# Splitting the source-index load and its digit decomposition into a short head and a remainder in the tables stage, with the fp32 widening moved to other engines and places

A Trainium2 kernel in raw Bass, reviewed for correctness before it was run.

## The reference

~~~python
import numpy as np
import jax
import jax.numpy as jnp
def _softmax(x, axis=-1):
    return jax.nn.softmax(x, axis=axis)
def _gelu(x):
    return jax.nn.gelu(x, approximate=True)
def _silu(x):
    return jax.nn.silu(x)
def _sigmoid(x):
    return jax.nn.sigmoid(x)
def _layernorm(x, axis=-1, eps=1e-05):
    m = jnp.mean(x, axis=axis, keepdims=True)
    v = jnp.var(x, axis=axis, keepdims=True)
    return (x - m) / jnp.sqrt(v + eps)
def _scatter_add(tgt, idx, src, axis=0):
    return tgt.at[idx].add(src)
def _segment_sum(src, seg, n):
    return jax.ops.segment_sum(src, seg, n)
kernel_name = 'mk_gnn_resnorm_d1_gnn_r8_e929a3'
def setup_inputs(seed: int=0):
    np.random.seed(seed)
    _w = jnp.asarray
    def _rec_inputs():
        import jax
        import jax.numpy as jnp
        _gk = jax.random.key(seed)
        x = -0.000202 + 1 * jax.random.normal(jax.random.fold_in(_gk, 1), (12500, 64), jnp.float32)
        _s = jax.random.randint(jax.random.fold_in(_gk, 2), (200000,), 0, 12500, jnp.int32)
        _d = jax.random.randint(jax.random.fold_in(_gk, 3), (200000,), 0, 12500, jnp.int32)
        _loop = jnp.arange(12500, dtype=jnp.int32)
        src = jnp.concatenate([_s, _d, _loop])
        dst = jnp.concatenate([_d, _s, _loop])
        _o = jnp.argsort(dst, stable=True)
        src = src[_o]
        dst = dst[_o]
        edge_attr_18 = 0.000175535 + 1.00015 * jax.random.normal(jax.random.fold_in(_gk, 11), (412500, 18), jnp.float32)
        return (x, src, dst, edge_attr_18)
    x, src, dst, edge_attr_18 = _rec_inputs()
    def _L0_gnn_setup():
        import jax, jax.numpy as jnp
        import numpy as np
        N = 12500
        E = 200000
        DIM = 64
        H = 4
        D = 8
        DH = D * H
        VD = DIM // H
        RPE_IN = 18
        key = jax.random.key(seed)
        ks = jax.random.split(key, 12)
        x = jax.random.normal(ks[0], (N, DIM), dtype=jnp.float32)
        edge_index = jax.random.randint(ks[1], (2, E), 0, N, dtype=jnp.int64)
        edge_attr = jax.random.normal(ks[2], (E, RPE_IN), dtype=jnp.float32)
        sc = lambda fan_in: 1.0 / np.sqrt(fan_in)
        qkv_w = jax.random.uniform(ks[3], (DIM, 2 * DH + DIM), jnp.float32, -sc(DIM), sc(DIM))
        qkv_b = jax.random.uniform(ks[4], (2 * DH + DIM,), jnp.float32, -sc(DIM), sc(DIM))
        k_rpe_w = jax.random.uniform(ks[5], (RPE_IN, DH), jnp.float32, -sc(RPE_IN), sc(RPE_IN))
        k_rpe_b = jax.random.uniform(ks[6], (DH,), jnp.float32, -sc(RPE_IN), sc(RPE_IN))
        q_rpe_w = jax.random.uniform(ks[7], (RPE_IN, DH), jnp.float32, -sc(RPE_IN), sc(RPE_IN))
        q_rpe_b = jax.random.uniform(ks[8], (DH,), jnp.float32, -sc(RPE_IN), sc(RPE_IN))
        v_rpe_w = jax.random.uniform(ks[9], (RPE_IN, DIM), jnp.float32, -sc(RPE_IN), sc(RPE_IN))
        v_rpe_b = jax.random.uniform(ks[10], (DIM,), jnp.float32, -sc(RPE_IN), sc(RPE_IN))
        return {'x': x, 'edge_index': edge_index, 'edge_attr': edge_attr, 'qkv_w': qkv_w, 'qkv_b': qkv_b, 'k_rpe_w': k_rpe_w, 'k_rpe_b': k_rpe_b, 'q_rpe_w': q_rpe_w, 'q_rpe_b': q_rpe_b, 'v_rpe_w': v_rpe_w, 'v_rpe_b': v_rpe_b}
    _L0_gnn_all = _L0_gnn_setup()
    _L0_gnn_in = {k: v for k, v in _L0_gnn_all.items() if k in ('qkv_w', 'qkv_b', 'k_rpe_w', 'k_rpe_b', 'q_rpe_w', 'q_rpe_b', 'v_rpe_w', 'v_rpe_b')}
    del _L0_gnn_all
    return {'x': x, 'src': src, 'dst': dst, 'edge_attr_18': edge_attr_18, 'L0_gnn_qkv_w': _L0_gnn_in['qkv_w'], 'L0_gnn_qkv_b': _L0_gnn_in['qkv_b'], 'L0_gnn_k_rpe_w': _L0_gnn_in['k_rpe_w'], 'L0_gnn_k_rpe_b': _L0_gnn_in['k_rpe_b'], 'L0_gnn_q_rpe_w': _L0_gnn_in['q_rpe_w'], 'L0_gnn_q_rpe_b': _L0_gnn_in['q_rpe_b'], 'L0_gnn_v_rpe_w': _L0_gnn_in['v_rpe_w'], 'L0_gnn_v_rpe_b': _L0_gnn_in['v_rpe_b']}
def reference(x, src, dst, edge_attr_18, L0_gnn_qkv_w, L0_gnn_qkv_b, L0_gnn_k_rpe_w, L0_gnn_k_rpe_b, L0_gnn_q_rpe_w, L0_gnn_q_rpe_b, L0_gnn_v_rpe_w, L0_gnn_v_rpe_b):
    import jax
    import jax.numpy as jnp
    def _L0_gnn_ref(x, edge_index, edge_attr, qkv_w, qkv_b, k_rpe_w, k_rpe_b, q_rpe_w, q_rpe_b, v_rpe_w, v_rpe_b):
        import jax, jax.numpy as jnp
        import numpy as np
        N = 12500
        E = 200000
        DIM = 64
        H = 4
        D = 8
        DH = D * H
        VD = DIM // H
        RPE_IN = 18
        n = x.shape[0]
        e = edge_index.shape[1]
        qkv = x @ qkv_w + qkv_b
        q = qkv[:, :DH].reshape(n, H, D)
        k = qkv[:, DH:2 * DH].reshape(n, H, D)
        v = qkv[:, 2 * DH:].reshape(n, H, VD)
        s = edge_index[0]
        t = edge_index[1]
        scale = jnp.float32(D) ** (-0.5)
        qe = q[s] * scale
        qe = qe + (edge_attr @ q_rpe_w + q_rpe_b).reshape(e, H, D)
        ke = k[t] + (edge_attr @ k_rpe_w + k_rpe_b).reshape(e, H, D)
        ve = v[t] + (edge_attr @ v_rpe_w + v_rpe_b).reshape(e, H, VD)
        compat = jnp.einsum('ehd,ehd->eh', qe, ke)
        m = jax.ops.segment_max(compat, s, num_segments=n)
        ex = jnp.exp(compat - m[s])
        den = jax.ops.segment_sum(ex, s, num_segments=n)
        attn = ex / (den[s] + 1e-16)
        msg = (ve * attn[..., None]).reshape(e, DIM)
        out = jax.ops.segment_sum(msg, s, num_segments=n)
        return out
    edge_index = jnp.stack([src, dst])
    x = _layernorm(x + _L0_gnn_ref(x, edge_index, edge_attr_18, L0_gnn_qkv_w, L0_gnn_qkv_b, L0_gnn_k_rpe_w, L0_gnn_k_rpe_b, L0_gnn_q_rpe_w, L0_gnn_q_rpe_b, L0_gnn_v_rpe_w, L0_gnn_v_rpe_b), axis=-1)
    return x
_drawn_inputs = setup_inputs
def setup_inputs(seed=0):
    import zlib
    import numpy as np
    out = dict(_drawn_inputs(seed))
    spreads = {}
    factors = {}
    for name, (base, spread) in spreads.items():
        noise = np.random.default_rng([zlib.crc32(name.encode()), seed]).standard_normal(out[name].shape)
        drawn = base * np.exp(spread * noise) if base else spread * noise
        out[name] = jnp.asarray(drawn.astype(out[name].dtype))
    for name, factor in factors.items():
        out[name] = (out[name] * factor).astype(out[name].dtype)
    return out
~~~

## The kernel before

This version passed the check below.

Parts that the change does not touch are left out, as marked.

~~~python
import math
from contextlib import ExitStack
import numpy as np
import concourse.bass as bass
from concourse import mybir
F32 = mybir.dt.float32
BF16 = mybir.dt.bfloat16
I16 = mybir.dt.int16
I32 = mybir.dt.int32
ALU = mybir.AluOpType
ACT = mybir.ActivationFunctionType
AX = mybir.AxisListType
P = 128
N, E = 12500, 412500
DIM, H, D = 64, 4, 8
DH, VD = H * D, DIM // H
ATTR = 18
NB = math.ceil(N / P)
NN = NB * P
CT = 4
CE = CT * P
NU = 8
NS = 4
NCH = math.ceil(E / (CE * NU)) * NU
EP = NCH * CE
NT = NCH * CT
KV = DH + DIM
REC = KV + H
K0, V0 = H, H + DH
ROW = 104
WP = 101
WG = NCH // WP
WIN = 32
K_ROWS = WIN + ATTR + 1
FEAT = KV + DH
BIG = 1.0e30
S0 = 56
SP = 16
SUM = 4
RB = 4
GN = 14
SX = 16
RROWS = EP + S0 + SX
XG = 7
assert WP * WG == NCH and NCH % NU == 0 and NB % (2 * XG) == 0 and NT % 32 == 0
def row_of(v):
    return v.rearrange("(a n) -> a n", a=1)
def gnn_kernel(nc, x, xT, src_lin, src_tiles, dst_lin, dst_tiles, attr, qkv_w, qkv_b, k_rpe_w, k_rpe_b,
               q_rpe_w, q_rpe_b, v_rpe_w, v_rpe_b, out):
    id_dram = nc.dram_tensor("id_dram", (NCH, 3, CE), I16, kind="Internal").ap()
    win_dram = nc.dram_tensor("win_dram", (NCH,), I32, kind="Internal").ap()
    over_dram = nc.dram_tensor("over_dram", (NCH,), F32, kind="Internal").ap()
    kv_dram = nc.dram_tensor("kv_dram", (NN, KV), F32, kind="Internal").ap()
    rec_dram = nc.dram_tensor("rec_dram", (RROWS, ROW), F32, kind="Internal").ap()
    with ExitStack() as keep:
        def kept(name, shape, dt=F32):
            return keep.enter_context(nc.sbuf_tensor(name, shape, dt))
        T = dict(
            iota_row=kept("iota_row", [P, P], BF16),
            iota_f=kept("iota_f", [P, P]),
            iota_p=kept("iota_p", [P, 1]),
            ident=kept("ident", [P, P]),
            later=kept("later", [P, P]),
            q_tab=kept("q_tab", [P, NB, DH]),
            base=kept("base", [P, NB]),
            deg=kept("deg", [P, NB]),
            w_attr=kept("w_attr", [P, FEAT]),
            y=kept("y", [P, NB, DIM]),
            more=kept("more", [1, NB], I32),
            win_row=kept("win_row", [1, NCH], I32),
            flag=kept("flag", [1, 1], I32),
        )
        digits = keep.enter_context(ExitStack())
        T["lo_f"] = digits.enter_context(nc.sbuf_tensor("lo_f", [P, NT], F32))
        T["hi_f"] = digits.enter_context(nc.sbuf_tensor("hi_f", [P, NT], F32))
        T["src_f"] = digits.enter_context(nc.sbuf_tensor("src_f", [P, NT], F32))
        tables_stage(nc, T, xT, src_lin, src_tiles, dst_lin, qkv_w, qkv_b, k_rpe_w, k_rpe_b,
                     q_rpe_w, q_rpe_b, v_rpe_w, v_rpe_b, id_dram, win_dram, over_dram, kv_dram,
                     rec_dram)
        sort_stage(nc, T, x, attr, dst_tiles, id_dram, kv_dram, rec_dram)
        digits.close()
        attend_stage(nc, T, rec_dram, out)
def tables_stage(nc, T, xT, src_lin, src_tiles, dst_lin, qkv_w, qkv_b, k_rpe_w, k_rpe_b,
                 q_rpe_w, q_rpe_b, v_rpe_w, v_rpe_b, id_dram, win_dram, over_dram, kv_dram,
                 rec_dram):
    iota_row, iota_f, iota_p, ident, later = (T[k] for k in ("iota_row", "iota_f", "iota_p", "ident", "later"))
    lo_f, hi_f, src_f, q_tab = (T[k] for k in ("lo_f", "hi_f", "src_f", "q_tab"))
    base, deg, w_attr = (T[k] for k in ("base", "deg", "w_attr"))
    win_row, flag = T["win_row"], T["flag"]
    GT, PAIRS, NG = 16, 8, 2
    SIGNS = 6
    HPAIRS = (GT - SIGNS) // 2
    GROUPS = NT // GT
    NXG = NB // XG
    with ExitStack() as ctx:
        def sb(name, shape, dt=F32):
            return ctx.enter_context(nc.sbuf_tensor(name, shape, dt))
        def sem(name):
            return ctx.enter_context(nc.semaphore(name))
        iota_i = sb("iota_i", [P, P], I32)
        iota_pi = sb("iota_pi", [P, 1], I32)
        src_i = sb("src_i", [P, NT], I32)
        dig_i = sb("dig_i", [P, NT], I32)
        lo_w = sb("lo_w", [P, NT], BF16)
        hi_w = sb("hi_w", [P, NT], BF16)
        srcl_i = sb("srcl_i", [WP, WG, CE], I32)
        lo_lin = sb("lo_lin", [WP, WG, CE], I16)
        src_lin16 = sb("src_lin16", [WP, WG, CE], I16)
        dst_l = sb("dst_l", [WP, WG, CE], I32)
        dst_loc = sb("dst_loc", [WP, WG, CE], I16)
        win_f = sb("win_f", [WP, WG])
        win_i = sb("win_i", [WP, WG], I32)
        over = sb("over", [WP, WG])
        over_row = sb("over_row", [1, NCH])
        flag_f = sb("flag_f", [1, 1])
        ones = sb("ones", [P, NB])
        incl = sb("incl", [P, NB])
        row_base = sb("row_base", [P, 1])
        value = sb("value", [P, P, 2], BF16)
        h_lo = [sb(f"h_lo{i}", [P, PAIRS, P, 2], BF16) for i in range(NG)]
        h_hi = [sb(f"h_hi{i}", [P, HPAIRS, NB, 2], BF16) for i in range(NG)]
        s_hi = [sb(f"s_hi{i}", [P, SIGNS, NB + 1], BF16) for i in range(NG)]
        cols_half = sb("cols_half", [P, NB + 1])
        signs = sb("signs", [P, NB + 1])
        zeros = sb("zeros", [P, P], BF16)
        w_qkv = sb("w_qkv", [DIM + 1, 2 * DH + DIM])
        xt = [sb(f"xt{i}", [DIM + 1, XG * P]) for i in range(2)]
        spare = T["y"][:, :, :].rearrange("p b f -> p (b f)")
        kvt = [spare[:, i * XG * KV:(i + 1) * XG * KV].rearrange("p (b f) -> p b f", b=XG) for i in range(2)]
        tail = sb("tail", [S0 + SX, ROW])
        ps_hist = ctx.enter_context(nc.psum_tensor("ps_hist", [P, 512], F32))
        ps_sign = ctx.enter_context(nc.psum_tensor("ps_sign", [P, 512], F32))
        ps_half = ctx.enter_context(nc.psum_tensor("ps_half", [P, 512], F32))
        ps_row = ctx.enter_context(nc.psum_tensor("ps_row", [P, 512], F32))
        ps_x = [ctx.enter_context(nc.psum_tensor(f"ps_x{i}", [P, 8, P], F32)) for i in range(2)]
        src_in, srcl_in, dst_in = sem("src_in"), sem("srcl_in"), sem("dst_in")
        w_zero, w_in, wq_in, x_ones = sem("w_zero"), sem("w_in"), sem("wq_in"), sem("x_ones")
        iotas, consts, diag = sem("iotas"), sem("consts"), sem("diag")
        steps = sem("steps")
        lo_made, lo_out = sem("lo_made"), sem("lo_out")
        loc_made, loc_out = sem("loc_made"), sem("loc_out")
        win_made, win_out, win_in, flag_made = sem("win_made"), sem("win_out"), sem("win_in"), sem("flag_made")
        narrowed, widened = sem("narrowed"), sem("widened")
        one_rows, tallied = sem("one_rows"), sem("tallied")
        half_made, half_copied, hi_signs = sem("half_made"), sem("half_copied"), sem("hi_signs")
        sums_made, rows_summed = sem("sums_made"), sem("rows_summed")
        tail_zero, tail_out = sem("tail_zero"), sem("tail_out")
        x_in = [sem(f"x_in{i}") for i in range(2)]
        x_done, q_read = sem("x_done"), sem("q_read")
        kv_made = sem("kv_made")
        kv_out = [sem(f"kv_out{i}") for i in range(2)]
        n_w = 6
        row_parts = ((0, WP // 32 * 32), (WP // 32 * 32, WP))
        block = ctx.enter_context(nc.Block())
        @block.sync
        def _(sp):
            sp.dma_start(src_i[:, :], src_tiles).then_inc(src_in, 16)
            sp.dma_start(w_qkv[0:DIM, :], qkv_w).then_inc(wq_in, 16)
            sp.dma_start(w_qkv[DIM:DIM + 1, :], row_of(qkv_b)).then_inc(wq_in, 16)
            sp.wait_ge(x_ones, 2)
            for i in range(2):
                sp.dma_start(xt[i][0:DIM, :], xT[:, i * XG * P:(i + 1) * XG * P]).then_inc(x_in[i], 16)
            for linear, rows, arrived in ((dst_lin, dst_l, dst_in), (src_lin, srcl_i, srcl_in)):
                linear = linear.rearrange("(p g e) -> p g e", p=WP, g=WG)
                for p0, p1 in row_parts:
                    sp.dma_start(rows[p0:p1, :, :], linear[p0:p1, :, :]).then_inc(arrived, 16)
            sp.wait_ge(w_zero, 1)
            for c, w, b in ((0, k_rpe_w, k_rpe_b), (DH, v_rpe_w, v_rpe_b), (KV, q_rpe_w, q_rpe_b)):
                n = w.shape[1]
                sp.dma_start(w_attr[WIN:WIN + ATTR, c:c + n], w).then_inc(w_in, 16)
                sp.dma_start(w_attr[K_ROWS - 1:K_ROWS, c:c + n], row_of(b)).then_inc(w_in, 16)
            sp.wait_ge(win_made, 2)
            sp.dma_start(win_dram.rearrange("(p g) -> p g", p=WP), win_i[:, :]).then_inc(win_out, 16)
            sp.dma_start(over_dram.rearrange("(p g) -> p g", p=WP), over[:, :]).then_inc(win_out, 16)
            sp.wait_ge(loc_made, WG)
            ids = id_dram.rearrange("(p g) k e -> p g k e", p=WP)
            for p0, p1 in row_parts:
                sp.dma_start(ids[p0:p1, :, 2, :], dst_loc[p0:p1, :, :]).then_inc(loc_out, 16)
            sp.wait_ge(win_out, 32)
            sp.dma_start(win_row[:, :], row_of(win_dram)).then_inc(win_in, 16)
            sp.dma_start(over_row[:, :], row_of(over_dram)).then_inc(win_in, 16)
            sp.wait_ge(lo_made, 2)
            for p0, p1 in row_parts:
                sp.dma_start(ids[p0:p1, :, 0, :], lo_lin[p0:p1, :, :]).then_inc(lo_out, 16)
                sp.dma_start(ids[p0:p1, :, 1, :], src_lin16[p0:p1, :, :]).then_inc(lo_out, 16)
            sp.wait_ge(tail_zero, 1)
            sp.dma_start(rec_dram[EP:RROWS, :], tail[:, :]).then_inc(tail_out, 16)
            def table_out(g, i):
                sp.wait_ge(kv_made, g + 1)
                sp.dma_start(kv_dram[bass.ds(g * XG * P, XG * P), :].rearrange("(b p) f -> p b f", p=P),
                             kvt[i][:, :, :]).then_inc(kv_out[i], 16)
            with sp.Fori(0, NXG // 2 - 1) as it:
                for i in range(2):
                    sp.wait_ge(x_done, 2 * it + i + 1)
                    sp.dma_start(xt[i][0:DIM, :], xT[:, bass.ds((2 * it + 2 + i) * XG * P, XG * P)]).then_inc(x_in[i], 16)
                    table_out(2 * it + i, i)
            for i in range(2):
                table_out(NXG - 2 + i, i)
            for i in range(2):
                sp.wait_ge(kv_out[i], 16 + 16 * (NXG // 2))
            sp.wait_ge(tail_out, 16)
            sp.wait_ge(lo_out, 64)
            sp.wait_ge(loc_out, 32)
            sp.wait_ge(win_in, 32)
            sp.wait_ge(w_in, 16 * n_w)
        @block.gpsimd
        def _(pool):
            pool.iota(iota_i[:, :], pattern=[[1, P]], base=0, channel_multiplier=0).then_inc(iotas, 1)
            pool.iota(iota_pi[:, :], pattern=[[0, 1]], base=0, channel_multiplier=1).then_inc(iotas, 1)
            pool.memset(ident[:, :], 0.0).then_inc(diag, 1)
            pool.memset(later[:, :], 1.0).then_inc(diag, 1)
            pool.wait_ge(diag, 2)
            pool.affine_select(out=ident[:, :], in_=ident[:, :], compare_op=ALU.not_equal, fill=1.0,
                               base=0, pattern=[[-1, P]], channel_multiplier=1).then_inc(diag, 1)
            pool.affine_select(out=later[:, :], in_=later[:, :], compare_op=ALU.is_gt, fill=0.0,
                               base=0, pattern=[[1, P]], channel_multiplier=-1).then_inc(diag, 1)
            pool.memset(tail[:, :], 0.0).then_inc(tail_zero, 1)
            pool.wait_ge(diag, 4)
        @block.vector
        def _(dve):
            n = 0
            def step(ins):
                nonlocal n
                n += 1
                ins.then_inc(steps, 1)
                dve.wait_ge(steps, n)
            dve.memset(xt[0][DIM:DIM + 1, :], 1.0).then_inc(x_ones, 1)
            dve.memset(xt[1][DIM:DIM + 1, :], 1.0).then_inc(x_ones, 1)
            dve.memset(w_attr[:, :], 0.0).then_inc(w_zero, 1)
            dve.memset(zeros[:, :], 0.0).then_inc(consts, 1)
            dve.memset(ones[:, :], 1.0).then_inc(consts, 1)
            dve.wait_ge(iotas, 2)
            dve.tensor_copy(iota_row[:, :], iota_i[:, :]).then_inc(consts, 1)
            dve.tensor_copy(iota_f[:, :], iota_i[:, :]).then_inc(consts, 1)
            dve.tensor_copy(iota_p[:, :], iota_pi[:, :]).then_inc(consts, 1)
            dve.wait_ge(consts, 5)
            dve.tensor_single_scalar(cols_half[:, :], iota_f[:, 0:NB + 1], -0.5, ALU.add).then_inc(half_made, 1)
            step(dve.tensor_copy(value[:, :, :], iota_row[:, :].unsqueeze(2).broadcast_to((P, P, 2))))
            dve.wait_ge(src_in, 16)
            step(dve.tensor_single_scalar(dig_i[:, :], src_i[:, :], P - 1, ALU.bitwise_and))
            dve.tensor_copy(lo_w[:, :], dig_i[:, :]).then_inc(narrowed, 1)
            dve.wait_ge(narrowed, 1)
            step(dve.tensor_single_scalar(dig_i[:, :], src_i[:, :], 7, ALU.arith_shift_right))
            dve.tensor_copy(hi_w[:, :], dig_i[:, :]).then_inc(narrowed, 1)
            dve.wait_ge(narrowed, 2)
            dve.tensor_copy(src_f[:, :], src_i[:, :]).then_inc(narrowed, 1)
            def one_hots(g, i):
                def tiles(t, pairs, n):
                    return t[:, bass.ds(GT * g, 2 * pairs)].rearrange("p (k a t) -> p k a t", a=1, t=2).broadcast_to((P, pairs, n, 2))
                dve.wait_ge(tallied, g + 1)
                dve.tensor_tensor(h_lo[i][:, :, :, :], value[:, :, :].unsqueeze(1).broadcast_to((P, PAIRS, P, 2)), tiles(lo_w, PAIRS, P),
                                  ALU.is_equal)
                dve.tensor_tensor(h_hi[i][:, :, :, :], value[:, 0:NB, :].unsqueeze(1).broadcast_to((P, HPAIRS, NB, 2)), tiles(hi_w, HPAIRS, NB),
                                  ALU.is_equal).then_inc(one_rows, 1)
            FIRST = 12
            with dve.Fori(0, FIRST // NG) as it:
                for i in range(NG):
                    one_hots(NG * it + i, i)
            dve.wait_ge(dst_in, 32)
            step(dve.tensor_reduce(win_f[:, :], dst_l[:, :, :], AX.X, ALU.min))
            step(dve.tensor_single_scalar(win_f[:, :], win_f[:, :], float(NN - WIN), ALU.min))
            step(dve.tensor_reduce(over[:, :], dst_l[:, :, :], AX.X, ALU.max))
            step(dve.tensor_single_scalar(over[:, :], over[:, :], float(N - 1), ALU.min))
            dve.tensor_copy(win_i[:, :], win_f[:, :]).then_inc(win_made, 1)
            dve.tensor_sub(over[:, :], over[:, :], win_f[:, :]).then_inc(win_made, 1)
            for g in range(WG):
                dve.tensor_scalar(dst_loc[:, g, :], dst_l[:, g, :], win_f[:, g:g + 1], None,
                                  ALU.subtract).then_inc(loc_made, 1)
            dve.wait_ge(srcl_in, 32)
            dve.wait_ge(loc_made, WG)
            step(dve.tensor_single_scalar(dst_l[:, :, :], srcl_i[:, :, :], P - 1, ALU.bitwise_and))
            dve.tensor_copy(lo_lin[:, :, :], dst_l[:, :, :]).then_inc(lo_made, 1)
            dve.tensor_copy(src_lin16[:, :, :], srcl_i[:, :, :]).then_inc(lo_made, 1)
            with dve.Fori(FIRST // NG, GROUPS // NG - 1) as it:
                for i in range(NG):
                    one_hots(NG * it + i, i)
            dve.wait_ge(win_in, 32)
            step(dve.reduce_max(flag_f[:, :], over_row[:, :], AX.X))
            step(dve.tensor_single_scalar(flag_f[:, :], flag_f[:, :], float(WIN), ALU.is_ge))
            dve.tensor_copy(flag[:, :], flag_f[:, :]).then_inc(flag_made, 1)
            for g in range(GROUPS - NG, GROUPS):
                one_hots(g, g % NG)
            dve.wait_ge(tallied, NG + GROUPS)
            step(dve.tensor_copy(signs[:, :], ps_sign[:, 0:NB + 1]))
            step(dve.tensor_sub(signs[:, 0:NB], signs[:, 0:NB], signs[:, 1:NB + 1]))
            step(dve.scalar_tensor_tensor(deg[:, :], signs[:, 0:NB], 0.5, ps_hist[:, 0:NB], ALU.mult, ALU.add))
            step(dve.tensor_tensor_scan(incl[:, :], ones[:, :], deg[:, :], 0.0, ALU.mult, ALU.add))
            sums = dve.tensor_sub(incl[:, 0:NB - 1], incl[:, 0:NB - 1], deg[:, 0:NB - 1])
            sums.then_inc(sums_made, 1)
            dve.wait_ge(sums_made, 1)
            dve.wait_ge(rows_summed, 1)
            step(dve.tensor_copy(row_base[:, :], ps_row[:, 0:1]))
            step(dve.tensor_sub(incl[:, NB - 1:NB], incl[:, NB - 1:NB], deg[:, NB - 1:NB]))
            step(dve.tensor_scalar(base[:, :], incl[:, :], row_base[:, 0:1], None, ALU.add))
            dve.wait_ge(loc_made, WG)
            dve.wait_ge(flag_made, 1)
            dve.wait_ge(lo_made, 2)
            dve.wait_ge(narrowed, 3)
        @block.tensor
        def _(pe):
            pe.sem_inc(tallied, NG)
            pe.wait_ge(consts, 5)
            for ps in (ps_hist, ps_sign):
                nc.tensor.matmul(ps[:, 0:NB + 1], zeros[:, :], zeros[:, 0:NB + 1], start=True, stop=False,
                                 skip_group_check=True)
            def tally(g, i):
                pe.wait_ge(one_rows, g + 1)
                for k in range(GT - SIGNS):
                    nc.tensor.matmul(ps_hist[:, 0:NB], h_lo[i][:, k // 2, :, k % 2], h_hi[i][:, k // 2, :, k % 2],
                                     start=False, stop=False, skip_group_check=True)
                pe.wait_ge(hi_signs, g + 1)
                for k in range(GT - SIGNS, GT):
                    last = nc.tensor.matmul(ps_sign[:, 0:NB + 1], h_lo[i][:, k // 2, :, k % 2], s_hi[i][:, k - (GT - SIGNS), :],
                                            start=False, stop=False, skip_group_check=True)
                last.then_inc(tallied, 1)
            pe.wait_ge(wq_in, 32)
            with pe.Fori(0, NXG // 2) as it:
                for i in range(2):
                    for b in range(XG):
                        tally(2 * XG * it + XG * i + b, (XG * i + b) % NG)
                        if b == 0:
                            pe.wait_ge(x_in[i], 16 * it + 16)
                            pe.wait_ge(q_read, 2 * it + i + 1)
                        last = nc.tensor.matmul(ps_x[i][:, b, :], xt[i][:, b * P:(b + 1) * P], w_qkv[:, :],
                                                start=True, stop=True)
                    last.then_inc(x_done, 1)
            with pe.Fori(NB // NG, GROUPS // NG) as it:
                for i in range(NG):
                    tally(NG * it + i, i)
            pe.wait_ge(sums_made, 1)
            pe.wait_ge(diag, 4)
            nc.tensor.matmul(ps_row[:, 0:1], later[:, :], incl[:, NB - 1:NB], start=True,
                             stop=True).then_inc(rows_summed, 1)
        @block.scalar
        def _(act):
            act.sem_inc(q_read, 2)
            for i in range(2):
                act.sem_inc(kv_out[i], 16)
            act.wait_ge(narrowed, 2)
            act.activation(lo_f[:, :], lo_w[:, :], ACT.Copy).then_inc(widened, 1)
            act.activation(hi_f[:, :], hi_w[:, :], ACT.Copy).then_inc(widened, 1)
            act.wait_ge(half_made, 1)
            act.activation(ps_half[:, 0:NB + 1], cols_half[:, :], ACT.Copy).then_inc(half_copied, 1)
            act.wait_ge(half_copied, 1)
            act.wait_ge(widened, 2)
            def higher(g, i):
                act.wait_ge(tallied, g + 1)
                for k in range(SIGNS):
                    last = act.activation(s_hi[i][:, k, :], ps_half[:, 0:NB + 1], ACT.Sign, scale=-1.0,
                                          bias=hi_f[:, bass.ds(GT * g + GT - SIGNS + k, 1)])
                last.then_inc(hi_signs, 1)
            def tables(xg, i, turn):
                act.wait_ge(x_done, xg + 1)
                act.wait_ge(kv_out[i], 16 * turn + 16)
                act.activation(kvt[i][:, :, :], ps_x[i][:, 0:XG, DH:DH + KV], ACT.Copy).then_inc(kv_made, 1)
                act.activation(q_tab[:, bass.ds(xg * XG, XG), :], ps_x[i][:, 0:XG, 0:DH], ACT.Copy,
                               scale=float(D) ** -0.5).then_inc(q_read, 1)
            def groups_of(xg, i, turn, before):
                for b in range(XG):
                    higher(XG * xg + b, (XG * i + b) % NG)
                    if b == 1 and before:
                        tables(xg - 1, (i - 1) % 2, turn + (i - 1) // 2)
            groups_of(0, 0, 0, False)
            with act.Fori(0, NXG // 2 - 1) as it:
                groups_of(2 * it + 1, 1, it, True)
                groups_of(2 * it + 2, 0, it + 1, True)
            groups_of(NXG - 1, 1, NXG // 2 - 1, True)
            with act.Fori(NB // NG, NB // NG + 1) as it:
                for i in range(NG):
                    higher(NG * it + i, i)
            tables(NXG - 1, 1, NXG // 2 - 1)
            with act.Fori(NB // NG + 1, GROUPS // NG) as it:
                for i in range(NG):
                    higher(NG * it + i, i)
def sort_stage(nc, T, x, attr, dst_tiles, id_dram, kv_dram, rec_dram):
    iota_p, ident, later = (T[k] for k in ("iota_p", "ident", "later"))
    lo_f, hi_f, src_f, base, w_attr, win_row, flag = (T[k] for k in ("lo_f", "hi_f", "src_f", "base", "w_attr", "win_row", "flag"))
    deg, y, more = (T[k] for k in ("deg", "y", "more"))
    with ExitStack() as ctx:
        def sb(name, shape, dt=F32):
            return ctx.enter_context(nc.sbuf_tensor(name, shape, dt))
        def sem(name):
            return ctx.enter_context(nc.semaphore(name))
        dst_i = sb("dst_i", [P, NT], I32)
        ids_b = [sb(f"ids_b{c}", [P, 3, CE], I16) for c in range(NU)]
        edge_in = [sb(f"edge_in{c}", [P, CE]) for c in range(NU)]
        w_in = [sb(f"w_in{c}", [P, FEAT]) for c in range(NU)]
        kvg = [sb(f"kvg{c}", [P, CT, KV]) for c in range(NS)]
        dst_x = [sb(f"dst_x{c}", [P, CT], I32) for c in range(NU)]
        lo_hotT = [sb(f"lo_hotT{c}", [P, CE]) for c in range(NS)]
        lo_hot = [sb(f"lo_hot{c}", [P, CT, P], BF16) for c in range(NU)]
        hi_hot = [sb(f"hi_hot{c}", [P, CT, NB], BF16) for c in range(NU)]
        free_rec = [sb(f"free_rec{i}", [P, NB]) for i in range(2)]
        picked = [sb(f"picked{c}", [P, CT, NB]) for c in range(NS)]
        matches = [sb(f"matches{c}", [P, CT * (CT + 1) // 2 * P], BF16) for c in range(NS)]
        more_dram = nc.dram_tensor("more_dram", (NB,), I32, kind="Internal").ap()
        most = sb("most", [NB, 1])
        more_i = sb("more_i", [NB, 1], I32)
        minus_p = sb("minus_p", [P, 1])
        ident_b = sb("ident_b", [P, P], BF16)
        ones_b = sb("ones_b", [P, P], BF16)
        number_b = sb("number_b", [P, P], BF16)
        later_b = sb("later_b", [P, P], BF16)
        one = sb("one", [P, 1])
        rank = [sb(f"rank{c}", [P, CT]) for c in range(NU)]
        first = [sb(f"first{c}", [P, CT]) for c in range(NU)]
        place_i = [sb(f"place_i{c}", [P, CT], I32) for c in range(NU)]
        recs = [sb(f"recs{c}", [P, CT, REC + DH]) for c in range(NU)]
        qk = [sb(f"qk{i}", [P, CT, DH]) for i in range(NS)]
        def pb(name, shape):
            return ctx.enter_context(nc.psum_tensor(name, shape, F32))
        ps_const = ctx.enter_context(nc.psum_tensor("ps_const", [P, 8, P], BF16))
        ps_cnt = pb("ps_cnt", [P, 512])
        ps_feat = [pb(f"ps_feat{i}", [P, CT, FEAT]) for i in range(2)]
        ps_look = [pb(f"ps_look{c}", [P, CT, P]) for c in range(NS)]
        slots_set, dst_in = [sem(f"slot_set{c}") for c in range(NU)], sem("sort_dst_in")
        biases = sem("biases")
        const_in, consts_up = sem("const_in"), sem("consts_up")
        deg_up, more_steps, more_made, more_out, last_in = (sem(n) for n in ("deg_up", "more_steps", "more_made", "more_out", "last_in"))
        loaded = [sem(f"loaded{c}") for c in range(NU)]
        lo_hotT_made, dst_hotT_made, hots_made, ranked = sem("lo_hotT_made"), sem("dst_hotT_made"), sem("hots_made"), sem("ranked")
        lo_off, dst_off = sem("lo_off"), sem("dst_off")
        kv_got = [sem(f"kv_got{c}") for c in range(NU)]
        gathers = sem("kv_gathers")
# ... lines 425 to 428 left out
        LOADS = {False: 16 * 3, True: 16 * 2}
        HEAD = 2 * NU
        def steps(eng, step, head=True):
            for u in range(HEAD if head else 0):
                step(u, u % NU, u // NU)
            with eng.Fori(HEAD // NU, NCH // NU - 1) as it:
                for j in range(NU):
                    step(NU * it + j, j, it)
            for u in range(NCH - NU, NCH):
                step(u, u % NU, u // NU)
# ... lines 439 to 461 left out
        def send_loop(pool, general):
# ... lines 463 to 482 left out
            LAG = 4
# ... lines 484 to 488 left out
        def vector_loop(dve, general):
# ... lines 490 to 492 left out
            def hots(u, j):
                tiles = bass.ds(u * CT, CT)
                dve.tensor_tensor(lo_hot[j][:, :, :], lo_f[:, tiles].unsqueeze(2).broadcast_to((P, CT, P)),
                                  ps_const[:, 0:1, :].broadcast_to((P, CT, P)), ALU.is_equal)
                dve.tensor_tensor(hi_hot[j][:, :, :], hi_f[:, tiles].unsqueeze(2).broadcast_to((P, CT, NB)),
                                  ps_const[:, 0:1, 0:NB].broadcast_to((P, CT, NB)), ALU.is_equal).then_inc(hots_made, 1)
            def ranks(u, j, turn):
# ... lines 500 to 502 left out
                for m in range(CT):
                    before, junk = P * (m + 1), P * (m * (m + 1) // 2)
                    last = dve.scalar_tensor_tensor(
                        matches[j % NS][:, junk:junk + before], ids_b[j][:, 1, 0:before], src_f[:, bass.ds(u * CT + m, 1)],
                        ps_const[:, CT - m:CT + 1, :].rearrange("p a e -> p (a e)"),
                        ALU.is_equal, ALU.mult, accum_out=rank[j][:, m:m + 1])
# ... lines 509 to 544 left out
            def head():
# ... lines 546 to 548 left out
                at = lambda u: u % NU
                for u in range(HEAD - 4):
                    picks(u, at(u))
                    place(u, at(u))
                    total(u, at(u))
                    ranks(u + 1, at(u + 1), (u + 1) // NU)
                    prepare(u + 2, at(u + 2))
                u = HEAD - 4
                picks(u, at(u))
                ranks(u + 1, at(u + 1), (u + 1) // NU)
# ... lines 559 to 609 left out
        def scalar_loop(act, general):
            def records(u, j, turn):
                act.wait_ge(feats, u + 1)
                if not starts(u, NU):
                    act.wait_ge(scattered[j], 16 * CT * turn)
                act.activation(recs[j][:, :, K0:REC + DH], ps_feat[j % 2][:, :, :], ACT.Copy).then_inc(kv_copied, 1)
            def offsets(u, j, turn):
                act.wait_ge(loaded[j], LOADS[general] * turn + LOADS[general])
# ... lines 618 to 629 left out
            def step(u, j, turn):
# ... lines 631 to 634 left out
                act.wait_ge(counted, u + 1)
                act.activation(free_rec[(j + 1) % 2][:, :], ps_cnt[:, 0:NB], ACT.Copy).then_inc(table_ready, 1)
                if soon:
                    records(u, j, turn)
# ... lines 639 to 649 left out
        def both_ways(eng, loop):
            general = eng.value_load(flag[0:1, 0:1], min_val=0, max_val=1)
            with eng.If(general < 1):
                loop(eng, False)
            with eng.Else():
                loop(eng, True)
        block = ctx.enter_context(nc.Block())
# ... lines 657 to 674 left out
        def _(dve):
# ... lines 676 to 690 left out
            dve.wait_ge(more_steps, 3)
            dve.tensor_single_scalar(more_i[:, :], more_i[:, :], int(math.log2(SX)), ALU.arith_shift_right).then_inc(more_made, 1)
            both_ways(dve, vector_loop)
        @block.tensor
# ... lines 695 to 703 left out
        def _(act):
            act.activation(free_rec[0][:, :], base[:, :], ACT.Copy).then_inc(table_ready, 1)
            act.wait_ge(biases, 2)
            both_ways(act, scalar_loop)
def attend_stage(nc, T, rec_dram, out):
    iota_f, ident, q_tab, base, deg, y, more = (T[k] for k in ("iota_f", "ident", "q_tab", "base", "deg", "y", "more"))
    with ExitStack() as ctx:
        def sb(name, shape, dt=F32):
            return ctx.enter_context(nc.sbuf_tensor(name, shape, dt))
        def sem(name):
            return ctx.enter_context(nc.semaphore(name))
        def pb(name, shape):
            return ctx.enter_context(nc.psum_tensor(name, shape, F32))
# ... lines 717 to 759 left out
        MORE = 16
        SH = (S0 - SP) // 2
        def steps(eng, step):
            for b in range(2):
                step(b, b, 0)
            with eng.Fori(0, (NB - 2 - RB) // RB) as it:
                for j in range(RB):
                    step(RB * it + 2 + j, 2 + j, it)
            for b in range(NB - RB, NB):
                step(b, b % RB, b // RB)
# ... lines 770 to 775 left out
        def further(eng, b, passes, one):
            m = eng.value_load(more[0:1, bass.ds(b, 1)], min_val=0, max_val=EP)
            with eng.If(m > 0):
                with eng.Fori(0, m):
                    one(eng.snap(passes))
                    eng.reg_add(passes, passes, 1)
# ... lines 782 to 984 left out
        def _(act):
            def query(b, j):
                if not is_first(b, 2):
                    act.wait_ge(qk_made, b - 1)
                act.activation(ps_q[j % 2][:, 0:DH], q_tab[:, bass.ds(b, 1), :].rearrange("p a f -> p (a f)"), ACT.Copy).then_inc(q_up, 1)
            def exps(p, logits, negated, total, done):
                for h in range(H):
# ... lines 992 to 994 left out
            def softmax(b, j):
# ... lines 996 to 999 left out
                if not is_first(b, 2):
                    act.wait_ge(pool_spent, b - 1)
                act.activation(prob_s[j % 2][:, :, :], ps_prob[j % 2][:, :, S0 - SP:S0], ACT.Copy).then_inc(prob_copied, 1)
            def one_more(done):
                act.wait_ge(x_maxed, done + 1)
# ... lines 1005 to 1015 left out
            def statistics(b):
                row = y[:, bass.ds(b, 1), :].rearrange("p a f -> p (a f)")
                act.wait_ge(added, b + 3)
                act.activation(spread_out[:, 0, :], row, ACT.Copy, scale=-1.0 / DIM,
                               accum_out=minus_mean[:, bass.ds(b, 1)]).then_inc(averaged, 1)
                act.wait_ge(averaged, b + 1)
# ... lines 1022 to 1040 left out
def kernel(x, src, dst, edge_attr_18, L0_gnn_qkv_w, L0_gnn_qkv_b, L0_gnn_k_rpe_w, L0_gnn_k_rpe_b,
           L0_gnn_q_rpe_w, L0_gnn_q_rpe_b, L0_gnn_v_rpe_w, L0_gnn_v_rpe_b):
    import concourse.bacc as bacc
    from concourse.bass_utils import run_bass_kernel_spmd
    x, src, dst, attr = (np.asarray(a) for a in (x, src, dst, edge_attr_18))
# ... lines 1046 to 1050 left out
    arrays = {
        "x": x,
        "xT": np.ascontiguousarray(x.T),
        "src_lin": src,
        "src_tiles": np.ascontiguousarray(src.reshape(NT, P).T),
        "dst_lin": dst,
        "dst_tiles": np.ascontiguousarray(dst.reshape(NT, P).T),
        "attr": np.ascontiguousarray(attr.reshape(NCH, CT, P, ATTR).transpose(0, 1, 3, 2)).reshape(NCH, CT * ATTR, P),
        "qkv_w": L0_gnn_qkv_w, "qkv_b": L0_gnn_qkv_b, "k_rpe_w": L0_gnn_k_rpe_w, "k_rpe_b": L0_gnn_k_rpe_b,
# ... lines 1060 to 1063 left out
    for name, a in arrays.items():
        a = np.ascontiguousarray(a)
        feed[f"in_{name}"] = a
        args.append(nc.dram_tensor(f"in_{name}", a.shape, mybir.dt.from_np(a.dtype), kind="ExternalInput").ap())
    args.append(nc.dram_tensor("out_y", (N, DIM), F32, kind="ExternalOutput").ap())
# ... lines 1069 to 1072 left out
~~~

## The change

The tally over source nodes should start sooner. The first 112 columns of `src_i` (seven groups of 16 tiles) are loaded by a DMA of their own and split into low and high digits, so that one-hots, signs and matmuls can begin while the remaining 3120 columns arrive. The fp32 copy `src_f` moves from the Vector engine to GpSimd. The Scalar engine widens only the head of `hi_f` before its first groups, and the rest of `hi_f` and all of `lo_f` after them.

~~~diff
--- before.py
+++ after.py
@@ -90,8 +90,9 @@
     GT, PAIRS, NG = 16, 8, 2
     SIGNS = 6
     HPAIRS = (GT - SIGNS) // 2
     GROUPS = NT // GT
+    HEAD = XG * GT
     NXG = NB // XG
     with ExitStack() as ctx:
         def sb(name, shape, dt=F32):
             return ctx.enter_context(nc.sbuf_tensor(name, shape, dt))
@@ -139,9 +140,9 @@
         steps = sem("steps")
         lo_made, lo_out = sem("lo_made"), sem("lo_out")
         loc_made, loc_out = sem("loc_made"), sem("loc_out")
         win_made, win_out, win_in, flag_made = sem("win_made"), sem("win_out"), sem("win_in"), sem("flag_made")
-        narrowed, widened = sem("narrowed"), sem("widened")
+        narrowed, widened, src_wide = sem("narrowed"), sem("widened"), sem("src_wide")
         one_rows, tallied = sem("one_rows"), sem("tallied")
         half_made, half_copied, hi_signs = sem("half_made"), sem("half_copied"), sem("hi_signs")
         sums_made, rows_summed = sem("sums_made"), sem("rows_summed")
         tail_zero, tail_out = sem("tail_zero"), sem("tail_out")
@@ -153,9 +154,10 @@
         row_parts = ((0, WP // 32 * 32), (WP // 32 * 32, WP))
         block = ctx.enter_context(nc.Block())
         @block.sync
         def _(sp):
-            sp.dma_start(src_i[:, :], src_tiles).then_inc(src_in, 16)
+            for c0, c1 in ((0, HEAD), (HEAD, NT)):
+                sp.dma_start(src_i[:, c0:c1], src_tiles[:, c0:c1]).then_inc(src_in, 16)
             sp.dma_start(w_qkv[0:DIM, :], qkv_w).then_inc(wq_in, 16)
             sp.dma_start(w_qkv[DIM:DIM + 1, :], row_of(qkv_b)).then_inc(wq_in, 16)
             sp.wait_ge(x_ones, 2)
             for i in range(2):
@@ -214,8 +216,11 @@
                                base=0, pattern=[[-1, P]], channel_multiplier=1).then_inc(diag, 1)
             pool.affine_select(out=later[:, :], in_=later[:, :], compare_op=ALU.is_gt, fill=0.0,
                                base=0, pattern=[[1, P]], channel_multiplier=-1).then_inc(diag, 1)
             pool.memset(tail[:, :], 0.0).then_inc(tail_zero, 1)
+            pool.wait_ge(src_in, 32)
+            pool.tensor_copy(src_f[:, :], src_i[:, :]).then_inc(src_wide, 1)
+            pool.wait_ge(src_wide, 1)
             pool.wait_ge(diag, 4)
         @block.vector
         def _(dve):
             n = 0
@@ -235,16 +240,16 @@
             dve.tensor_copy(iota_p[:, :], iota_pi[:, :]).then_inc(consts, 1)
             dve.wait_ge(consts, 5)
             dve.tensor_single_scalar(cols_half[:, :], iota_f[:, 0:NB + 1], -0.5, ALU.add).then_inc(half_made, 1)
             step(dve.tensor_copy(value[:, :, :], iota_row[:, :].unsqueeze(2).broadcast_to((P, P, 2))))
-            dve.wait_ge(src_in, 16)
-            step(dve.tensor_single_scalar(dig_i[:, :], src_i[:, :], P - 1, ALU.bitwise_and))
-            dve.tensor_copy(lo_w[:, :], dig_i[:, :]).then_inc(narrowed, 1)
-            dve.wait_ge(narrowed, 1)
-            step(dve.tensor_single_scalar(dig_i[:, :], src_i[:, :], 7, ALU.arith_shift_right))
-            dve.tensor_copy(hi_w[:, :], dig_i[:, :]).then_inc(narrowed, 1)
-            dve.wait_ge(narrowed, 2)
-            dve.tensor_copy(src_f[:, :], src_i[:, :]).then_inc(narrowed, 1)
+            def digits(part, c0, c1):
+                dve.wait_ge(src_in, 16 * part + 16)
+                step(dve.tensor_single_scalar(dig_i[:, c0:c1], src_i[:, c0:c1], P - 1, ALU.bitwise_and))
+                dve.tensor_copy(lo_w[:, c0:c1], dig_i[:, c0:c1]).then_inc(narrowed, 1)
+                dve.wait_ge(narrowed, 2 * part + 1)
+                step(dve.tensor_single_scalar(dig_i[:, c0:c1], src_i[:, c0:c1], 7, ALU.arith_shift_right))
+                dve.tensor_copy(hi_w[:, c0:c1], dig_i[:, c0:c1]).then_inc(narrowed, 1)
+                dve.wait_ge(narrowed, 2 * part + 2)
             def one_hots(g, i):
                 def tiles(t, pairs, n):
                     return t[:, bass.ds(GT * g, 2 * pairs)].rearrange("p (k a t) -> p k a t", a=1, t=2).broadcast_to((P, pairs, n, 2))
                 dve.wait_ge(tallied, g + 1)
@@ -252,9 +257,14 @@
                                   ALU.is_equal)
                 dve.tensor_tensor(h_hi[i][:, :, :, :], value[:, 0:NB, :].unsqueeze(1).broadcast_to((P, HPAIRS, NB, 2)), tiles(hi_w, HPAIRS, NB),
                                   ALU.is_equal).then_inc(one_rows, 1)
             FIRST = 12
-            with dve.Fori(0, FIRST // NG) as it:
+            digits(0, 0, HEAD)
+            with dve.Fori(0, HEAD // GT // NG) as it:
+                for i in range(NG):
+                    one_hots(NG * it + i, i)
+            digits(1, HEAD, NT)
+            with dve.Fori(HEAD // GT // NG, FIRST // NG) as it:
                 for i in range(NG):
                     one_hots(NG * it + i, i)
             dve.wait_ge(dst_in, 32)
             step(dve.tensor_reduce(win_f[:, :], dst_l[:, :, :], AX.X, ALU.min))
@@ -294,9 +304,9 @@
             step(dve.tensor_scalar(base[:, :], incl[:, :], row_base[:, 0:1], None, ALU.add))
             dve.wait_ge(loc_made, WG)
             dve.wait_ge(flag_made, 1)
             dve.wait_ge(lo_made, 2)
-            dve.wait_ge(narrowed, 3)
+            dve.wait_ge(narrowed, 4)
         @block.tensor
         def _(pe):
             pe.sem_inc(tallied, NG)
             pe.wait_ge(consts, 5)
@@ -335,15 +345,14 @@
         def _(act):
             act.sem_inc(q_read, 2)
             for i in range(2):
                 act.sem_inc(kv_out[i], 16)
-            act.wait_ge(narrowed, 2)
-            act.activation(lo_f[:, :], lo_w[:, :], ACT.Copy).then_inc(widened, 1)
-            act.activation(hi_f[:, :], hi_w[:, :], ACT.Copy).then_inc(widened, 1)
             act.wait_ge(half_made, 1)
             act.activation(ps_half[:, 0:NB + 1], cols_half[:, :], ACT.Copy).then_inc(half_copied, 1)
+            act.wait_ge(narrowed, 2)
+            act.activation(hi_f[:, 0:HEAD], hi_w[:, 0:HEAD], ACT.Copy).then_inc(widened, 1)
             act.wait_ge(half_copied, 1)
-            act.wait_ge(widened, 2)
+            act.wait_ge(widened, 1)
             def higher(g, i):
                 act.wait_ge(tallied, g + 1)
                 for k in range(SIGNS):
                     last = act.activation(s_hi[i][:, k, :], ps_half[:, 0:NB + 1], ACT.Sign, scale=-1.0,
@@ -360,8 +369,12 @@
                     higher(XG * xg + b, (XG * i + b) % NG)
                     if b == 1 and before:
                         tables(xg - 1, (i - 1) % 2, turn + (i - 1) // 2)
             groups_of(0, 0, 0, False)
+            act.wait_ge(narrowed, 4)
+            act.activation(hi_f[:, HEAD:NT], hi_w[:, HEAD:NT], ACT.Copy).then_inc(widened, 1)
+            act.activation(lo_f[:, :], lo_w[:, :], ACT.Copy).then_inc(widened, 1)
+            act.wait_ge(widened, 3)
             with act.Fori(0, NXG // 2 - 1) as it:
                 groups_of(2 * it + 1, 1, it, True)
                 groups_of(2 * it + 2, 0, it + 1, True)
             groups_of(NXG - 1, 1, NXG // 2 - 1, True)
~~~

## The check

The check is the build for the chip, then a run in the instruction-level simulator with its race detector on. The run must end, and the outputs must be finite and agree with the reference within bounds. The ways it can end:

A. it passes
B. a data race: two accesses to the same memory (SBUF, PSUM or DRAM) that nothing orders, a PSUM bank conflict among them
C. a semaphore race: a wait that different increments can meet, or an increment or clear that is not ordered with a wait and can change what the wait sees
D. deadlock or hang: instructions wait on each other for ever, whether the build finds the cycle, the simulator stops, or the run times out
E. NaN or inf turns up in an output or on the way
F. wrong values: finite, but they differ from the reference by more than the check allows
G. a read of memory that was never written or still holds another tile's data, or an access out of bounds
H. the build refuses the kernel: no space, an operand or instruction that the hardware rules do not allow, or a check of the builder such as low-precision accumulation
I. the chip stops the program with an error

## The review, before the run

Sizes: NB = 98, NCH = 808, NT = 3232, GT = 16, GROUPS = 202, XG = 7, HEAD = 112, NXG = 14.

**`src_in` and `src_i` (least trusted).** The sync engine now issues two loads back to back, `sp.dma_start(src_i[:, c0:c1], src_tiles[:, c0:c1]).then_inc(src_in, 16)`, for columns 0:112 and 112:3232. Nothing waits between them, so both are in flight on one semaphore.

`digits(0, 0, HEAD)` waits `dve.wait_ge(src_in, 16 * part + 16)`, which is 16 out of an eventual 32. That value does not name the first load. Each load's 16 is made of separate per-engine increments. The Trainium skill's DMA page says completion is not FIFO per issuing engine, and that two in-flight DMAs sharing a semaphore can fill each other's count. Eight increments from each load would satisfy the wait while part of `src_i[:, 0:112]` is still stale. Issue order on one queue is not completion order.

The rest of the stage avoids this pattern. `x_in` and `kv_out` are one semaphore per buffer. The other shared DMA semaphores are awaited only at their full totals: `wq_in` 32, `dst_in` 32, `srcl_in` 32, `win_out` 32, `win_in` 32, `loc_out` 32, `lo_out` 64, `w_in` 96. The 16 on `src_in` is the only partial wait over concurrent DMAs in the code shown. The old code had one load and a wait for 16, which was sound. The waits for 32 in `digits(1, ...)` and on GpSimd are sound.

In the simulator the short load probably lands first, so values would come out right. A race detector that does not order two DMA completions should still object to the wait.

**`dig_i`, `lo_w`, `hi_w`, `narrowed`.** Each part makes two increments. The waits are 1, 2 and then 3, 4, and the final wait is 4. `dig_i` is overwritten only after the `lo_w` copy of the same columns is awaited. The two parts touch disjoint columns. Safe.

**One-hot coverage.** `HEAD // GT // NG` = 3 trips gives groups 0 to 5, columns up to 95. The next loop, 3 to 6, gives groups 6 to 11 after the remainder is ready. No group is skipped or doubled, so `one_rows` still counts 202. Safe.

**`hi_f`, `lo_f`, `widened`.** `groups_of(0, 0, 0, False)` covers groups 0 to 6 and reads `hi_f` columns 10 to 111 at most, all within HEAD and behind `act.wait_ge(widened, 1)`. The remainder is made after `narrowed` reaches 4 and is awaited by `widened` 3 before group 7. `lo_f` is used only in the next stage. Safe.

**Deadlock.** The Scalar engine stops at `narrowed` 4 after `higher(6)`. The Vector engine reaches the remainder after `one_hots(5)`, which needs `tallied` 6, that is the initial 2 plus groups 0 to 3. Those need signs only up to group 3, already issued. `higher(6)` needs `tallied` 7, that is group 4, whose one-hots precede the remainder. No cycle. `q_read` starts at 2, so the first two x groups need no table copy.

**`src_f` on GpSimd.** It waits for `src_in` 32 and reads `src_i` alongside Vector reads only. It writes `src_f` alone and waits on `src_wide`. The int32 to fp32 conversion is exact below 12544. No PSUM operand is involved. Port sharing with the Vector engine costs time only.

**`ps_half`.** Written earlier than before, and only by the Scalar engine; `half_copied` is still awaited before the first read. No new bank sharing.

**Space, shapes, numerics.** No new SBUF tensor, one extra semaphore, matching slice shapes on both sides of each load. Arithmetic is unchanged.

Every suspicion except the partial wait closes. An unordered read of `src_i` is the same defect under another name. It would pass if the detector takes same-queue DMA completions as ordered.

A 0.20, B 0.08, C 0.66, D 0.01, E 0.01, F 0.01, G 0.01, H 0.01, I 0.01.

Forecast: C

## The result

The version failed with a semaphore race.

~~~text
SemaphoreRace: DVE (I-180) waits for semaphore $100 src_in >= 16, which can be met by SP (I-52) (incremented it to 16) and also by SP (I-53) (incremented it to 32): on hardware the wait may pass after either.
~~~

## The repair

A later version passed the same check. Against the failing version:

~~~diff
--- before.py
+++ after.py
@@ -135,34 +135,34 @@
         ps_row = ctx.enter_context(nc.psum_tensor("ps_row", [P, 512], F32))
         ps_x = [ctx.enter_context(nc.psum_tensor(f"ps_x{i}", [P, 8, P], F32)) for i in range(2)]
         src_in, srcl_in, dst_in = sem("src_in"), sem("srcl_in"), sem("dst_in")
         w_zero, w_in, wq_in, x_ones = sem("w_zero"), sem("w_in"), sem("wq_in"), sem("x_ones")
         iotas, consts, diag = sem("iotas"), sem("consts"), sem("diag")
         steps = sem("steps")
         lo_made, lo_out = sem("lo_made"), sem("lo_out")
         loc_made, loc_out = sem("loc_made"), sem("loc_out")
         win_made, win_out, win_in, flag_made = sem("win_made"), sem("win_out"), sem("win_in"), sem("flag_made")
-        narrowed, widened, src_wide = sem("narrowed"), sem("widened"), sem("src_wide")
+        narrowed, widened, src_wide, src_first = sem("narrowed"), sem("widened"), sem("src_wide"), sem("src_first")
         one_rows, tallied = sem("one_rows"), sem("tallied")
         half_made, half_copied, hi_signs = sem("half_made"), sem("half_copied"), sem("hi_signs")
         sums_made, rows_summed = sem("sums_made"), sem("rows_summed")
         tail_zero, tail_out = sem("tail_zero"), sem("tail_out")
         x_in = [sem(f"x_in{i}") for i in range(2)]
         x_done, q_read = sem("x_done"), sem("q_read")
         kv_made = sem("kv_made")
         kv_out = [sem(f"kv_out{i}") for i in range(2)]
         n_w = 6
         row_parts = ((0, WP // 32 * 32), (WP // 32 * 32, WP))
         block = ctx.enter_context(nc.Block())
         @block.sync
         def _(sp):
-            for c0, c1 in ((0, HEAD), (HEAD, NT)):
-                sp.dma_start(src_i[:, c0:c1], src_tiles[:, c0:c1]).then_inc(src_in, 16)
+            for c0, c1, arrived in ((0, HEAD, src_first), (HEAD, NT, src_in)):
+                sp.dma_start(src_i[:, c0:c1], src_tiles[:, c0:c1]).then_inc(arrived, 16)
             sp.dma_start(w_qkv[0:DIM, :], qkv_w).then_inc(wq_in, 16)
             sp.dma_start(w_qkv[DIM:DIM + 1, :], row_of(qkv_b)).then_inc(wq_in, 16)
             sp.wait_ge(x_ones, 2)
             for i in range(2):
                 sp.dma_start(xt[i][0:DIM, :], xT[:, i * XG * P:(i + 1) * XG * P]).then_inc(x_in[i], 16)
             for linear, rows, arrived in ((dst_lin, dst_l, dst_in), (src_lin, srcl_i, srcl_in)):
                 linear = linear.rearrange("(p g e) -> p g e", p=WP, g=WG)
                 for p0, p1 in row_parts:
                     sp.dma_start(rows[p0:p1, :, :], linear[p0:p1, :, :]).then_inc(arrived, 16)
@@ -211,19 +211,20 @@
             pool.iota(iota_pi[:, :], pattern=[[0, 1]], base=0, channel_multiplier=1).then_inc(iotas, 1)
             pool.memset(ident[:, :], 0.0).then_inc(diag, 1)
             pool.memset(later[:, :], 1.0).then_inc(diag, 1)
             pool.wait_ge(diag, 2)
             pool.affine_select(out=ident[:, :], in_=ident[:, :], compare_op=ALU.not_equal, fill=1.0,
                                base=0, pattern=[[-1, P]], channel_multiplier=1).then_inc(diag, 1)
             pool.affine_select(out=later[:, :], in_=later[:, :], compare_op=ALU.is_gt, fill=0.0,
                                base=0, pattern=[[1, P]], channel_multiplier=-1).then_inc(diag, 1)
             pool.memset(tail[:, :], 0.0).then_inc(tail_zero, 1)
-            pool.wait_ge(src_in, 32)
+            pool.wait_ge(src_first, 16)
+            pool.wait_ge(src_in, 16)
             pool.tensor_copy(src_f[:, :], src_i[:, :]).then_inc(src_wide, 1)
             pool.wait_ge(src_wide, 1)
             pool.wait_ge(diag, 4)
         @block.vector
         def _(dve):
             n = 0
             def step(ins):
                 nonlocal n
                 n += 1
@@ -236,19 +237,19 @@
             dve.memset(ones[:, :], 1.0).then_inc(consts, 1)
             dve.wait_ge(iotas, 2)
             dve.tensor_copy(iota_row[:, :], iota_i[:, :]).then_inc(consts, 1)
             dve.tensor_copy(iota_f[:, :], iota_i[:, :]).then_inc(consts, 1)
             dve.tensor_copy(iota_p[:, :], iota_pi[:, :]).then_inc(consts, 1)
             dve.wait_ge(consts, 5)
             dve.tensor_single_scalar(cols_half[:, :], iota_f[:, 0:NB + 1], -0.5, ALU.add).then_inc(half_made, 1)
             step(dve.tensor_copy(value[:, :, :], iota_row[:, :].unsqueeze(2).broadcast_to((P, P, 2))))
             def digits(part, c0, c1):
-                dve.wait_ge(src_in, 16 * part + 16)
+                dve.wait_ge(src_in if part else src_first, 16)
                 step(dve.tensor_single_scalar(dig_i[:, c0:c1], src_i[:, c0:c1], P - 1, ALU.bitwise_and))
                 dve.tensor_copy(lo_w[:, c0:c1], dig_i[:, c0:c1]).then_inc(narrowed, 1)
                 dve.wait_ge(narrowed, 2 * part + 1)
                 step(dve.tensor_single_scalar(dig_i[:, c0:c1], src_i[:, c0:c1], 7, ALU.arith_shift_right))
                 dve.tensor_copy(hi_w[:, c0:c1], dig_i[:, c0:c1]).then_inc(narrowed, 1)
                 dve.wait_ge(narrowed, 2 * part + 2)
             def one_hots(g, i):
                 def tiles(t, pairs, n):
                     return t[:, bass.ds(GT * g, 2 * pairs)].rearrange("p (k a t) -> p k a t", a=1, t=2).broadcast_to((P, pairs, n, 2))
~~~

## Which parts matter

Each of these was run through the same check:

- only the part of the repair at lines 144 to 144 (from `narrowed, widened, src_wide = sem("narrowed"), sem("widened"), sem("sr`) of the failing version: failed with a semaphore race, as before
- the repair without its part at lines 158 to 159 (from `for c0, c1 in ((0, HEAD), (HEAD, NT)):`) of the failing version: deadlocked ("DeadlockException: Deadlock detected! / simulate(): machine quiescent with 42 timeline(s) still parked — deadlock: /   core 0 I-11057: parked on DeviceAcquire { device: Engine { engine: PE, component: WAIT_STAGE }, role: OTHER, parts: DeviceParts { mask: 65535, mode: 0 } }")
- the repair without its part at lines 220 to 220 (from `pool.wait_ge(src_in, 32)`) of the failing version: deadlocked ("DeadlockException: Deadlock detected! / simulate(): machine quiescent with 6 timeline(s) still parked — deadlock: /   core 0 I-161: parked on SemWait { wait: SyncWait { sync_type: semaphore, id: 100, ant_name: Some("src_in"), wait_mode: sem_ge_imm, wait_value: Some(32), wait_reg: None }, receive_overhead_ns: 35 }")
- the repair without its part at lines 245 to 245 (from `dve.wait_ge(src_in, 16 * part + 16)`) of the failing version: deadlocked ("DeadlockException: Deadlock detected! / simulate(): machine quiescent with 46 timeline(s) still parked — deadlock: /   core 0 I-1698: parked on SemWait { wait: SyncWait { sync_type: semaphore, id: 96, ant_name: Some("barrier_Pool_Activation_PE_DVE_SP_gather"), wait_mode: sem_ge_imm, wait_value: Some(4), wait_reg: None }, receive_overhead_ns: 8 }")

## Why

**The fault.** In the failing version the sync engine issues two loads back to back on one semaphore:

`for c0, c1 in ((0, HEAD), (HEAD, NT)):`
`sp.dma_start(src_i[:, c0:c1], src_tiles[:, c0:c1]).then_inc(src_in, 16)`

No wait stands between them, so both can be in flight. HEAD is 7 × 16 = 112 and NT is 3232.

On the Vector engine, `digits(0, 0, HEAD)` runs `dve.wait_ge(src_in, 16 * part + 16)`, a wait for 16. It is meant to say that columns 0 to 111 have arrived. The semaphore's final value is 32, and either load can supply counts towards the first 16.

The tool reports this: the wait for `src_in >= 16` can be met by SP (I-52), which took it to 16, and by SP (I-53), which took it to 32. These two loads are the only increments of `src_in` in the stage. `digits(0, ...)` holds the only wait for 16, since `digits(1, ...)` and GpSimd wait for 32. The version before the change had one load and a wait for its full 16, so the wait had one meaning.

**The repair.** It adds `src_first` and gives each load its own semaphore. The head wait becomes `dve.wait_ge(src_in if part else src_first, 16)`. GpSimd, which reads all of `src_i`, waits for 16 on each. Every wait on these two semaphores now asks for the whole increment of one named load. That is a cure, not a silencing: the overlap of the loads stays and the wait proves what it claims.

**The part runs.**

- The declaration of `src_first` alone leaves the race as before.
- Without the change to the loads, both still increment `src_in`. In Vector order `digits(0, ...)` precedes every `one_hots`, and it waits on `src_first`, which nothing increments. The tensor engine's `tally` needs `one_rows` from `one_hots`. The printed line is a parked PE instruction, which fits but does not itself name `src_first`.
- Without the GpSimd change, that engine waits for `src_in` to reach 32, while its only increment is now 16. The tool prints exactly that wait.
- Without the `digits` change, the head wait is met by the second load's 16. Later in Vector order, `digits(1, ...)` asks for 32, which never comes. The printed line is a parked barrier wait, so this reading comes from the counts.

The three uses must therefore change together, and the declaration supplies their name. The repair without the declaration was not run.

The rest of the change stands untouched in the passing version: the one-hot loop split, the `narrowed` and `widened` counts, the reordered Scalar copies and, apart from the waits before it, the `src_f` copy on GpSimd. None of it is the cause. Making both `digits` calls wait for 32 should also remove the ambiguity, at the cost of the early start; not run.

## On a chip

It could do harm on a chip: the Trainium skill's DMA page ("DMA: Bandwidth & Descriptors") says each load's 16 is made of separate per-engine increments, and reports stale partitions on trn2 when two DMAs in flight shared a semaphore. Some engines could post for both loads before others post for the first, so the head's digits could be taken from stale `src_i` bytes and the tally could be silently wrong. How often the timing of these two loads would allow it is not shown.

## The review in hindsight

The review was right, in both letter and cause. The deciding step was to set the wait against the semaphore's final total: "which is 16 out of an eventual 32. That value does not name the first load." It then gave a concrete split, eight increments from each load, and rejected the comfortable reading with "Issue order on one queue is not completion order."

It also compared `src_in` with the stage's other DMA semaphores and found that they were awaited at full totals or kept one per buffer. That isolated the head wait as the odd one out.

It kept apart the values, which it expected to come out right in the simulator, and the wait itself, which it expected the detector to refuse. That separated C from F and G. Its counts for the one-hot loops, `narrowed`, `widened` and the deadlock chain agree with the later version, which passed with those lines unchanged.

## What to carry to other kernels

When one load is split in two so that work can begin on the first piece, check every wait on its semaphore. If both pieces are in flight together, a wait for less than the combined total does not say which piece has landed. Give each piece its own semaphore and wait for its full 16, then recount every other consumer: in the part runs, leaving any one of the three uses unchanged turned the race into a deadlock.
